# A change to a kernel

A Trainium2 kernel in raw Bass. Each change is traced through the code before it is run; then its result is given, and at the end why.

## The inputs

From the reference program:

~~~python
kernel_name = 'mk_perceiver_d2_seqx_r8_4ee57b'
~~~

The reference program's inputs, by name, type and shape:

~~~text
x: float32 [16, 64, 256]
ctx_512: float32 [16, 128, 64]
L0_xattn_Wq: float32 [2048, 256]
L0_xattn_w_kc_q: float32 [16, 128, 192]
L0_xattn_w_kc_kv: float32 [16, 128, 64]
L0_xattn_W_qr: float32 [16, 192, 64]
L0_xattn_W_kr: float32 [16, 64, 64]
L0_xattn_Wo: float32 [256, 2048]
L0_attn_c_attn_w: float32 [256, 768]
L0_attn_c_attn_b: float32 [768]
L0_attn_c_proj_w: float32 [256, 256]
L0_attn_c_proj_b: float32 [256]
L0_attn_cam_gate: float32 [128]
L0_attn_cam_w0: float32 [1]
L0_attn_cam_w1: float32 [1]
L0_ffn_w_gate: float32 [1024, 256]
L0_ffn_w_up: float32 [1024, 256]
L0_ffn_w_down: float32 [256, 1024]
L0_ffn_ln_weight: float32 [1024]
L1_xattn_Wq: float32 [2048, 256]
L1_xattn_w_kc_q: float32 [16, 128, 192]
L1_xattn_w_kc_kv: float32 [16, 128, 64]
L1_xattn_W_qr: float32 [16, 192, 64]
L1_xattn_W_kr: float32 [16, 64, 64]
L1_xattn_Wo: float32 [256, 2048]
L1_attn_W_Q: float32 [16, 256, 128]
L1_attn_b_Q: float32 [16, 128]
L1_attn_W_K: float32 [16, 256, 128]
L1_attn_b_K: float32 [16, 128]
L1_attn_W_V: float32 [16, 256, 128]
L1_attn_b_V: float32 [16, 128]
L1_attn_W_O: float32 [16, 128, 256]
L1_attn_b_O: float32 [256]
L1_ffn_w_gating: float32 [2, 256, 1024]
L1_ffn_w_linear: float32 [1024, 256]
~~~

## The kernel

This version passes the check below. Parts that the changes do not touch are left out, as marked.

~~~python
from contextlib import ExitStack
import numpy as np
import concourse.bass as bass
from concourse import mybir
ALU = mybir.AluOpType
ACT = mybir.ActivationFunctionType
AX = mybir.AxisListType
F32 = mybir.dt.float32
F16 = mybir.dt.float16
BF16 = mybir.dt.bfloat16
F8 = mybir.dt.float8e4
P = 128
B, S, D = 16, 64, 256
L, DC, DCQ, R, K = 128, 64, 192, 64, 128
# ... lines 15 to 18 left out
TH = TILES // 2
BH = B // 2
# ... lines 21 to 31 left out
def wait(eng, sem, value):
    if isinstance(value, int) and value <= 0:
        return
    eng.wait_ge(sem, value)
# ... lines 36 to 38 left out
def accumulate(nc, out, factors):
    last = len(factors) - 1
    for n, (lhs, rhs) in enumerate(factors):
        mm = nc.tensor.matmul(out, lhs, rhs, start=(n == 0), stop=(n == last))
    return mm
def split_factors(hi, lo, other_hi, other_lo):
    return [(hi, other_hi), (hi, other_lo), (lo, other_hi)]
def normalise_steps(nc, g, tag, first_bank=6, store=None, groups=((0, TH), (TH, TILES))):
    m = g.m
    moments_done, rstd_done = g.sem(f"{tag}_moments"), g.sem(f"{tag}_rstd")
    normed, turned = g.sem(f"{tag}_normed"), g.sem(f"{tag}_turned")
# ... lines 50 to 61 left out
        rows = slice(*groups[q])
# ... lines 63 to 66 left out
        rows = slice(*groups[q])
# ... lines 68 to 70 left out
    def scale(dve, q):
        dve.wait_ge(rstd_done, q + 1)
        for t in range(*groups[q]):
            nc.vector.tensor_scalar(m.all_xn[:, t, :], m.x[:, t, :], m.all_moments[:, t, 0:1],
                                    m.all_rstd[:, t:t + 1], ALU.subtract, ALU.mult).then_inc(normed, 1)
    def transpose(pe, k):
# ... lines 77 to 82 left out
        mm.then_inc(turned, 1)
    def high(act, k):
        act.wait_ge(turned, k + 1)
        if store:
            store(turn[k % 2], k).then_inc(hi_done, 1)
        else:
            nc.scalar.activation(m.xt_hi[:, :, 2 * k:2 * k + 2, :], turn[k % 2], ACT.Copy).then_inc(hi_done, 1)
    def low(dve, k):
        dve.wait_ge(hi_done, k + 1)
        nc.vector.tensor_tensor(m.xt_lo[:, :, 2 * k:2 * k + 2, :], turn[k % 2],
                                m.xt_hi[:, :, 2 * k:2 * k + 2, :], ALU.subtract).then_inc(lo_done, 1)
# ... lines 94 to 117 left out
def rotate_keys_steps(nc, g, own):
# ... lines 119 to 121 left out
    kv_loaded, rotated = g.sem("kv_loaded"), g.sem("kv_rotated")
# ... lines 123 to 127 left out
    def gpsimd(pool):
# ... lines 129 to 132 left out
        for out, first, table in ((m.kv2[:, :, 0, :], kv[:], cos),
                                  (crossed[:, :, 0:hd], kv[:, :, hd:DC], sin[:, :, 0:hd]),
                                  (crossed[:, :, hd:DC], kv[:, :, 0:hd], sin[:, :, hd:DC])):
            nc.gpsimd.tensor_tensor(out=out, in0=first, in1=table, op=ALU.mult).then_inc(rotated, 1)
        pool.wait_ge(rotated, 3)
        nc.gpsimd.tensor_tensor(out=m.kv2[:, :, 0, :], in0=m.kv2[:, :, 0, :], in1=crossed[:],
                                op=ALU.add).then_inc(rotated, 1)
        pool.wait_ge(rotated, 4)
        nc.gpsimd.tensor_scalar(m.kv2[:, :, 1, :], m.kv2[:, :, 0, :], 1.0, None, ALU.mult).then_inc(rotated, 1)
    bank = [g.bank[k][:] for k in (6, 7)]
    def tensor(pe, groups):
        for q in groups:
            pe.wait_ge(rotated, 5)
# ... lines 146 to 150 left out
    def scalar(act, groups):
        for q in groups:
            act.wait_ge(kv_turned, q + 1)
            nc.scalar.activation(m.kvt_hi[:, 4 * q:4 * q + 4, :],
                                 bank[q % 2].rearrange("p (b l) -> p b l", b=4), ACT.Copy).then_inc(kv_hi, 1)
    def vector(dve, groups):
        for q in groups:
            dve.wait_ge(kv_hi, q + 1)
            nc.vector.tensor_tensor(m.kvt_lo[:, 4 * q:4 * q + 4, :],
                                    bank[q % 2].rearrange("p (b l) -> p b l", b=4),
                                    m.kvt_hi[:, 4 * q:4 * q + 4, :], ALU.subtract).then_inc(kv_lo, 1)
# ... lines 162 to 172 left out
def latent_query_steps(nc, g, tag, done, first_bank, products=1):
    m = g.m
    hi_done, lo_done = g.sem(f"{tag}_q_hi"), g.sem(f"{tag}_q_lo")
    HD = P // 2
    def high(act, n, u, half):
        act.wait_ge(done, products * (2 * n + half + 1))
        src = g.bank[first_bank + half][:].rearrange("p (b s) -> p b s", b=BH)
        for e in range(2):
            nc.scalar.activation(m.q_stack[0:HD, half * BH:(half + 1) * BH, 2 * n + e, :],
                                 src[e * HD:(e + 1) * HD], ACT.Copy).then_inc(hi_done, 1)
    def low(dve, n, u, half):
        dve.wait_ge(hi_done, 2 * (2 * n + half) + 2)
        src = g.bank[first_bank + half][:].rearrange("p (b s) -> p b s", b=BH)
        for e in range(2):
            at = (slice(half * BH, (half + 1) * BH), 2 * n + e)
            nc.vector.tensor_tensor(m.q_stack[HD:P, at[0], at[1], :], src[e * HD:(e + 1) * HD],
                                    m.q_stack[0:HD, at[0], at[1], :], ALU.subtract).then_inc(lo_done, 1)
    lat = Fields()
    lat.high, lat.low, lat.hi_done, lat.lo_done = high, low, hi_done, lo_done
    return lat
def prepare_attention_weights(nc, g, own):
# ... lines 194 to 207 left out
    def split(pool):
# ... lines 209 to 211 left out
        nc.gpsimd.tensor_tensor(out=m.attn_w_lo[:], in0=raw[:], in1=m.attn_w_hi[:],
                                op=ALU.subtract).then_inc(stepped, 1)
# ... lines 214 to 219 left out
def ternary_weight_steps(nc, g, own):
# ... lines 221 to 230 left out
    def round_weights(pool):
        count = [0]
        def after(ins):
            count[0] += 1
            ins.then_inc(stepped, 1)
# ... lines 236 to 242 left out
        after(nc.gpsimd.tensor_tensor(out=inverse[:], in0=m.ffn_mean[:], in1=minus_one[:], op=ALU.pow))
# ... lines 244 to 252 left out
def cross_project_plain(nc, g):
    m, a = g.m, g.a
    Q2 = DCQ // 2
    with ExitStack() as own:
        def sb(name, shape, dt):
            return own.enter_context(nc.sbuf_tensor(name, shape, dt))
# ... lines 259 to 266 left out
        a_done, a_kept = g.sem("p0_a_done"), g.sem("p0_a_kept")
# ... lines 268 to 271 left out
        lat = latent_query_steps(nc, g, "p0", q_done, 4)
# ... lines 273 to 276 left out
        LOADS = 6
# ... lines 278 to 309 left out
        def _(pe):
            def multiply_a(n, u, i):
                pe.wait_ge(loaded[u], 16 * LOADS * (i + 1))
                wait(pe, a_kept, n)
# ... lines 314 to 317 left out
                mm.then_inc(a_done, 1)
# ... lines 319 to 324 left out
            def multiply_b(n, u):
                pe.wait_ge(a_kept, n + 1)
# ... lines 327 to 340 left out
            def project(n, u, half):
# ... lines 342 to 345 left out
                factors = []
# ... lines 347 to 349 left out
                accumulate(nc, g.bank[4 + half][:], factors).then_inc(q_done, 1)
# ... lines 351 to 370 left out
        def _(act):
            def keep_a(n):
                act.wait_ge(a_done, n + 1)
                wait(act, b_done, n)
                nc.scalar.activation(fold_a[:], bank_a, ACT.Copy).then_inc(a_kept, 1)
            def keep_o(n):
                act.wait_ge(o_done, n + 1)
                nc.scalar.activation(m.out_mat[:, n, :], bank_o, ACT.Copy).then_inc(o_kept, 1)
            def keep_b(n):
                act.wait_ge(b_done, n + 1)
                wait(act, m_done, n)
                nc.scalar.activation(fold_b[:], bank_b, ACT.Copy).then_inc(b_kept, 1)
            def keep_m(n, u):
                act.wait_ge(m_done, n + 1)
                wait(act, q_done, 2 * (n - 1))
                nc.scalar.activation(fold_hi[u][:], bank_m, ACT.Copy).then_inc(m_hi, 1)
# ... lines 387 to 405 left out
        def _(dve):
            def keep_m(n, u):
                dve.wait_ge(m_hi, n + 1)
                nc.vector.tensor_tensor(fold_lo[u][:], bank_m, fold_hi[u][:],
                                        ALU.subtract).then_inc(m_lo, 1)
# ... lines 411 to 421 left out
def cross_attention(nc, g, tag, load_ahead=None):
    m = g.m
    HP = PAIRS // 2
    with ExitStack() as own:
        def sb(name, shape, dt):
            return own.enter_context(nc.sbuf_tensor(f"{tag}_{name}", shape, dt))
# ... lines 428 to 436 left out
        turned, turn_kept = g.sem(f"{tag}_turned"), g.sem(f"{tag}_turn_kept")
# ... lines 438 to 448 left out
        def tile_loop(eng, step, after=lambda i: None):
# ... lines 450 to 459 left out
        def _(pe):
            def step(i, head, middle, tail):
                for u in range(2):
                    j, b = 2 * i + u, 2 * i + u - 2
                    if middle:
                        for q in range(2):
# ... lines 466 to 470 left out
                            mm.then_inc(turned, 1)
# ... lines 472 to 480 left out
                    if head:
                        for q in range(2):
                            wait(pe, exped, 2 * j + q - 1)
                            for n in range(HP):
                                at = 2 * (q * HP + n)
# ... lines 486 to 489 left out
                    if middle:
# ... lines 491 to 493 left out
                        for e in range(2):
                            mm = nc.tensor.matmul(
                                mix_bank[u][e * DC:(e + 1) * DC, :].rearrange("p (n s) -> p n s", n=PAIRS),
# ... lines 497 to 501 left out
        def _(act):
            def step(i, head, middle, tail):
                for u in range(2):
                    j = 2 * i + u
                    if head:
                        for q in range(2):
                            act.wait_ge(maxed, 2 * j + q + 1)
                            wait(act, turned, 2 * j + q - 3)
# ... lines 510 to 517 left out
        def _(pool):
            def step(i, head, middle, tail):
                for u in range(2):
# ... lines 521 to 524 left out
                    if head:
                        for q in range(2):
                            at = slice(q * HP, (q + 1) * HP)
                            pool.wait_ge(inverted, 2 * j + q + 1)
                            nc.gpsimd.tensor_tensor(
                                out=probs[u][:, at, :], in0=probs[u][:, at, :],
                                in1=inverse[u][:, at].unsqueeze(2).broadcast_to([P, HP, L]),
# ... lines 532 to 535 left out
        def _(dve):
            def invert(j, u):
                for q in range(2):
                    at = slice(q * HP, (q + 1) * HP)
                    dve.wait_ge(exped, 2 * j + q + 1)
                    wait(dve, normed, 2 * j + q - 3)
                    nc.vector.reciprocal(inverse[u][:, at], total[u][:, at]).then_inc(inverted, 1)
            def step(i, head, middle, tail):
                for u in range(2):
                    j, b = 2 * i + u, 2 * i + u - 2
                    if middle:
                        for q in range(2):
                            at = slice(q * HP, (q + 1) * HP)
                            dve.wait_ge(turned, 2 * b + q + 1)
                            wait(dve, mixed, b - 1)
                            nc.vector.tensor_copy(probs_t[u][:, at, :], turn_bank[q]).then_inc(turn_kept, 1)
                    if (head, middle)[u == 0]:
                        invert(j - 1, 1 - u)
                    if head:
                        for q in range(2):
                            at = slice(q * HP, (q + 1) * HP)
                            dve.wait_ge(scored, 2 * j + q + 1)
                            wait(dve, exped, 2 * j + q - 3)
                            nc.vector.tensor_reduce(neg_max[u][:, at], score_bank[q], AX.X, ALU.max,
# ... lines 560 to 584 left out
def self_attention_cam(nc, g):
    m = g.m
    SCALE = 1.0 / float(np.sqrt(D // H))
    with ExitStack() as own:
        def sb(name, shape, dt=F32):
            return own.enter_context(nc.sbuf_tensor(f"sa_{name}", shape, dt))
# ... lines 591 to 608 left out
        turned = [g.sem(f"sa_turned{w}") for w in range(2)]
# ... lines 610 to 639 left out
        def _(pe):
            def turn(w, t):
                pe.wait_ge(normed[w], t + 1)
                wait(pe, turn_kept[w], t)
                nc.tensor.transpose(turn_bank[w], probs[w][:], m.ident[:]).then_inc(turned[w], 1)
            def project_qk(i):
                wait(pe, qk_kept, i)
                for k in range(4):
                    factors = []
                    for c in range(CC):
                        ws = [w[:, c, k * P:(k + 1) * P] for w in (m.attn_w_hi, m.attn_w_lo)]
                        factors += split_factors(*ws, m.xt_hi[:, c, i, :], m.xt_lo[:, c, i, :])
                    mm = accumulate(nc, qk_bank[:, k, :], factors)
                mm.then_inc(qk_done, 1)
            def project_v(i):
                wait(pe, v_kept, i)
                factors = []
                for c in range(CC):
                    ws = [w[:, c, 2 * D:3 * D] for w in (m.attn_w_hi, m.attn_w_lo)]
                    factors += split_factors(m.xt_hi[:, c, i, :], m.xt_lo[:, c, i, :], *ws)
                accumulate(nc, v_bank, factors).then_inc(v_done, 1)
            def step(i, u, head, tail, ahead):
# ... lines 662 to 668 left out
                if tail:
                    pe.wait_ge(cam_kept, t + 1)
                    accumulate(nc, score_bank[1], [(qk[z][:, 0, :], qk[z][:, 2, :]),
# ... lines 672 to 686 left out
                if tail:
# ... lines 688 to 695 left out
                    accumulate(nc, out_bank, [(ctx_t[:, c, :], m.attn_proj[:, c, :])
# ... lines 697 to 701 left out
        def _(act):
# ... lines 703 to 706 left out
            def softmax_exp(w, t):
                act.wait_ge(maxed[w], t + 1)
                wait(act, turned[w], t)
                nc.scalar.activation(probs[w][:], masked[w][:], ACT.Exp, bias=neg_max[w][:], scale=-1.0,
                                     accum_out=total[w][:]).then_inc(exped[w], 1)
            def keep_turned(w, t, used):
                act.wait_ge(turned[w], t + 1)
                wait(act, used, t)
                nc.scalar.activation(probs_t[w][:], turn_bank[w], ACT.Copy).then_inc(turn_kept[w], 1)
            def step(i, u, head, tail, ahead):
# ... lines 717 to 732 left out
                if tail:
                    act.wait_ge(mixed, t + 1)
                    wait(act, out_done, t)
                    nc.scalar.activation(ctx_t[:], mix_bank, ACT.Copy).then_inc(mix_kept, 1)
# ... lines 737 to 797 left out
def ternary_ffn(nc, g):
    m = g.m
    FT, TWOS = FFN // P, TILES // 2
    with ExitStack() as own:
        def sb(name, shape, dt=F32):
            return own.enter_context(nc.sbuf_tensor(f"tf_{name}", shape, dt))
# ... lines 804 to 834 left out
        def _(pool):
            ln.gpsimd(pool)
            for k in range(TWOS):
# ... lines 838 to 841 left out
                rows = slice(2 * k, 2 * k + 2)
# ... lines 843 to 847 left out
        def _(pe):
# ... lines 849 to 856 left out
            def gate_up(t):
                for q in range(2):
                    cols = slice(q * 512, (q + 1) * 512)
                    wait(pe, silued, 2 * (t - 1) + q + 1)
                    accumulate(nc, gate_bank[q], [(x_t[:, c, t, :], m.ffn_w[0][:, c, cols])
                                                  for c in range(CC)]).then_inc(gated, 1)
                    wait(pe, multiplied, 2 * (t - 1) + q + 1)
                    accumulate(nc, up_bank[q], [(x_t[:, c, t, :], m.ffn_w[1][:, c, cols])
                                                for c in range(CC)]).then_inc(upped, 1)
            def down(t):
# ... lines 867 to 874 left out
                accumulate(nc, down_bank[t % 2], [(h_t[t % 2][:, c, :], m.ffn_w[2][:, c, :])
# ... lines 876 to 888 left out
        def _(act):
            def keep_x(q):
                act.wait_ge(x_turned, q + 1)
                nc.scalar.activation(x_t[:, :, q * TH:(q + 1) * TH, :], x_bank, ACT.Copy).then_inc(x_kept, 1)
# ... lines 893 to 898 left out
            def keep_h(t):
                act.wait_ge(h_turned, t + 1)
                wait(act, down_done, t - 1)
                nc.scalar.activation(h_t[t % 2][:], h_bank, ACT.Copy).then_inc(h_kept, 1)
# ... lines 903 to 918 left out
        def _(dve):
            def round_rows(q):
                rows = slice(q * TH, (q + 1) * TH)
# ... lines 922 to 937 left out
                nc.vector.tensor_scalar(x_int[:, rows, :], rounded[:, rows, :], ROUND, QUANT_MAX,
                                        ALU.subtract, ALU.min).then_inc(x_ready, 1)
# ... lines 940 to 946 left out
            def mean_squares(k):
                rows = slice(2 * k, 2 * k + 2)
# ... lines 949 to 955 left out
            def round_h(k):
                rows, u = slice(2 * k, 2 * k + 2), k % 2
# ... lines 958 to 979 left out
                nc.vector.tensor_scalar(h_int[u][:], h[u][:], ROUND, QUANT_MAX,
                                        ALU.subtract, ALU.min).then_inc(h_ready, 1)
# ... lines 982 to 1004 left out
            round_h(TWOS - 1)
            for t in range(TILES - 4, TILES):
                add(t)
def load_rotary_pair(nc, g, eng, n, u):
    m = g.m
    for dst, name in ((m.wq, "l1_wq"), (m.wkcq1, "l1_wkcq"), (m.wqr1, "l1_wqr"), (m.wkr, "l1_wkr"),
                      (m.wkv, "l1_wkv"), (m.wo, "l1_wo")):
        eng.dma_start(dst[u][:], g.a[name][n]).then_inc(g.r1_loaded[u], 16)
def cross_project_rotary(nc, g):
    m, a = g.m, g.a
# ... lines 1015 to 1036 stand in the diff
        q_hi, q_lo = g.sem("r1_q_hi"), g.sem("r1_q_lo")
        big_bank = [g.bank[k][:] for k in (0, 1, 2)]
        g_bank = [g.bank[3 + c][:, 0:2 * DCQ].rearrange("p (w h f) -> p w h f", w=2, h=2) for c in range(CC)]
        a_bank = g.bank[5][:, 0:2 * NCH * DC].rearrange("p (w c d) -> p w c d", w=2, c=NCH)
        o_bank = g.bank[5][:].rearrange("p (e n) -> p e n", e=2)
        latent_bank = [g.bank[6], g.bank[7]]
        LOADS, HD = 6, P // 2
        A_PARTS = ((0, 0, 96, 0, 0), (0, 96, 32, 1, 0), (1, 0, 64, 1, 32), (1, 64, 64, 2, 0),
                   (2, 0, 32, 2, 64), (2, 32, 32, 3, 0), (2, 64, 64, 3, 32))
        KEPT = ((0, 0, 96, 0), (0, 96, 32, 1), (2, 0, 32, 0), (2, 32, 32, 1), (2, 64, 64, 1))
        ln = normalise_steps(nc, g, "ln1")
        block = own.enter_context(nc.Block())
        STEPS = NCH * UNITS
        PER_QUAD = 2 * NCH
# ... lines 1051 to 1063 stand in the diff
            sp.dma_start(table_b[:], a["qtable_b"]).then_inc(tables, 16)
            for n in range(2, PAIRS):
                sp.wait_ge(g_done, n - 1)
                sp.wait_ge(a_done, n // 2)
                sp.wait_ge(o_done, n // 2)
                load_rotary_pair(nc, g, sp, n, n % 2)
        @block.tensor
        def _(pe):
            def multiply_g(quad, e):
                n = 2 * quad + e
                pe.wait_ge(loaded[e], 16 * LOADS * (quad + 1))
# ... lines 1075 to 1081 left out
            def multiply_a(quad):
                for e in range(2):
                    pe.wait_ge(loaded[e], 16 * LOADS * (quad + 1))
                wait(pe, o_kept, quad)
                for w in range(2):
                    for c, p0, rows, h, f0 in A_PARTS:
                        at = w * HALF + f0
                        mm = nc.tensor.matmul(a_bank[p0:p0 + rows, w, c, :], wqr[h // 2][:, h % 2, at:at + rows],
                                              wkr[h // 2][:, h % 2, :], start=True, stop=True)
                mm.then_inc(a_done, 1)
            def multiply_o(quad):
                pe.wait_ge(a_kept, quad + 1)
                for e in range(2):
                    for h in range(2):
                        mm = nc.tensor.matmul(o_bank[h * DC:(h + 1) * DC, e, :], wkv[e][:, h, :],
                                              wo[e][:, h, :], start=True, stop=True)
                mm.then_inc(o_done, 1)
            def big(k, w):
                unit, c = k // NCH, ORDER[k % NCH]
                quad, half = unit // 2, unit % 2
                if quad == 0 and k % NCH == 0 and w == 0:
                    pe.wait_ge(ln.ready, (half + 1) * ln.ready_count // 2)
                if half == 0 and k % NCH == 0 and w == 0:
                    pe.wait_ge(g_lo, 2 * quad + 2)
                index = 2 * k + w
                wait(pe, multiplied, index - 2)
                factors = []
                for q in range(CC):
                    xs = [x[:, q, half * TH:(half + 1) * TH, :] for x in (m.xt_hi, m.xt_lo)]
                    ws = [t[quad % 2][:, q, w, c * P:(c + 1) * P] for t in (big_hi, big_lo)]
                    factors += split_factors(*ws, *xs)
                accumulate(nc, big_bank[index % 3], factors).then_inc(big_done, 1)
            def fold(k):
                unit, c = k // NCH, ORDER[k % NCH]
# ... lines 1116 to 1137 stand in the diff
            multiply_o(0)
            ln.tensor(pe)
# ... lines 1140 to 1147 stand in the diff
                        multiply_g(quad + 1, place // 2)
                    if place == 3:
# ... lines 1150 to 1156 stand in the diff
            def keep_g(quad, e):
                n = 2 * quad + e
                act.wait_ge(g_done, n + 1)
                wait(act, big_done, 2 * PER_QUAD * (quad - 1))
                for c in range(CC):
                    nc.scalar.activation(
                        big_hi[quad % 2][:, c, :, e * DCQ:(e + 1) * DCQ].rearrange("p w (h f) -> p w h f", h=2),
                        g_bank[c], ACT.Copy).then_inc(g_hi, 1)
            def keep_a(quad):
                v = quad % 2
# ... lines 1167 to 1178 stand in the diff
            def high(unit, side):
                act.wait_ge(folded, NCH * (unit + 1))
                n, half = 2 * (unit // 2) + side, unit % 2
                src = latent_bank[side][:].rearrange("p (b s) -> p b s", b=BH)
                for e in range(2):
                    nc.scalar.activation(m.q_stack[0:HD, half * BH:(half + 1) * BH, 2 * n + e, :],
                                         src[e * HD:(e + 1) * HD], ACT.Copy).then_inc(q_hi, 1)
            for e in range(2):
                keep_g(0, e)
            keep_a(0)
            keep_o(0)
# ... lines 1190 to 1196 stand in the diff
                    if place in (0, 2):
                        keep_g(quad + 1, place // 2)
                    if place == 3:
# ... lines 1200 to 1205 stand in the diff
        def _(dve):
            def keep_g(quad, e):
                n = 2 * quad + e
                at = slice(e * DCQ, (e + 1) * DCQ)
                for c in range(CC):
                    dve.wait_ge(g_hi, CC * n + c + 1)
                    lo, hi = (t[quad % 2][:, c, :, at].rearrange("p w (h f) -> p w h f", h=2)
# ... lines 1213 to 1218 stand in the diff
                dve.wait_ge(big_done, index + 1)
                wait(dve, rotated, k - 1)
                src = big_bank[index % 3].rearrange("p (b s) -> p b s", b=BH).unsqueeze(1)\
                    .broadcast_to([P, 2, BH, S])
                nc.vector.tensor_tensor(
                    (times_a, times_b)[w][k % 2][:].rearrange("p t (b s) -> p t b s", b=BH), src,
                    (table_a, table_b)[w][:, c].unsqueeze(2).broadcast_to([P, 2, BH, S]),
                    ALU.mult).then_inc(multiplied, 1)
            def low(unit, side):
                n, half = 2 * (unit // 2) + side, unit % 2
                dve.wait_ge(q_hi, 2 * (2 * unit + side) + 2)
                src = latent_bank[side][:].rearrange("p (b s) -> p b s", b=BH)
                for e in range(2):
                    at = (slice(half * BH, (half + 1) * BH), 2 * n + e)
                    nc.vector.tensor_tensor(m.q_stack[HD:P, at[0], at[1], :], src[e * HD:(e + 1) * HD],
                                            m.q_stack[0:HD, at[0], at[1], :], ALU.subtract).then_inc(q_lo, 1)
            for q in range(2):
                ln.statistics(dve, q)
            for q in range(2):
                ln.scale(dve, q)
# ... lines 1239 to 1255 stand in the diff
    m, a = g.m, g.a
    for v in range(2):
        eng.dma_start(m.ra_raw[v][:], a["l1_attn_w"][v]).then_inc(g.ra_loaded[v], 16)
        eng.dma_start(m.ra_bias[v][:], a["l1_attn_b"][v]).then_inc(g.ra_bias_loaded[v], 16)
        eng.dma_start(m.ra_v_bias[v][:], a["l1_attn_bv"][v]).then_inc(g.ra_v_bias_loaded[v], 16)
    for dst, name in ((m.ra_cos, "rcos"), (m.ra_sin, "rsin"), (m.ra_mask, "causal_mask")):
        eng.dma_start(dst[:], a[name]).then_inc(g.ra_tables, 16)
    eng.dma_start(m.ra_out_bias[:], a["l1_attn_bo"].rearrange("(a n) -> a n", a=1).broadcast_to([P, D]))\
        .then_inc(g.ra_tables, 16)
    eng.dma_start(m.ra_wo[:], a["l1_attn_wo"]).then_inc(g.ra_wo_loaded, 16)
def self_attention_rotary(nc, g):
    m, a = g.m, g.a
    SCALE = 1.0 / float(np.sqrt(P))
    HD = P // 2
    with ExitStack() as own:
        def sb(name, shape, dt=F32):
            return own.enter_context(nc.sbuf_tensor(f"ra_{name}", shape, dt))
        raw, bias, v_bias, wo = m.ra_raw, m.ra_bias, m.ra_v_bias, m.ra_wo
        cos, sin, mask, out_bias = m.ra_cos, m.ra_sin, m.ra_mask, m.ra_out_bias
        w_hi = [sb(f"w_hi{v}", [P, 3, CC, P], F16) for v in range(2)]
        w_lo = [sb(f"w_lo{v}", [P, 3, CC, P], F16) for v in range(2)]
# ... lines 1277 to 1282 left out
        z_hi = [sb(f"z_hi{f}", [P, TH, P], F16) for f in range(2)]
        z_lo = [sb(f"z_lo{f}", [P, TH, P], F16) for f in range(2)]
        wo_hi, wo_lo = sb("wo_hi", [P, H, D], F16), sb("wo_lo", [P, H, D], F16)
# ... lines 1286 to 1295 left out
        turned, turn_kept = g.sem("ra_turned"), g.sem("ra_turn_kept")
# ... lines 1297 to 1307 left out
        UNITS = 2 * H
# ... lines 1309 to 1350 left out
        def _(pool):
            def split_low(h, v):
                pool.wait_ge(w_high, h + 1)
                nc.gpsimd.tensor_tensor(out=w_lo[v][:], in0=raw[v][:], in1=w_hi[v][:],
                                        op=ALU.subtract).then_inc(w_split, 1)
# ... lines 1356 to 1360 left out
            def step(n, f, i):
# ... lines 1362 to 1376 left out
                if isinstance(n, int) and n < 4:
                    heads = slice(n * HQ, (n + 1) * HQ)
                    pool.wait_ge(wo_high, n + 1)
                    nc.gpsimd.tensor_tensor(out=wo_lo[:, heads, :], in0=wo[:, heads, :], in1=wo_hi[:, heads, :],
                                            op=ALU.subtract).then_inc(wo_low, 1)
            unit_loop(pool, step)
        @block.tensor
        def _(pe):
            def project_to(n, v, rows, k):
                wait(pe, crossing, 2 * n + k - 1)
                factors = []
                for c in range(CC):
                    xs = [x[:, c, rows, :] for x in (m.xt_hi, m.xt_lo)]
                    factors += split_factors(w_hi[v][:, k, c, :], w_lo[v][:, k, c, :], *xs)
                accumulate(nc, qk_bank[k][:], factors).then_inc(qk_done, 1)
            def step(n, f, i):
                project, score, mix, out = stages(n)
                e, v = f % 2, f // 2
                rows = slice(e * TH, (e + 1) * TH)
# ... lines 1396 to 1408 left out
                if mix:
# ... lines 1410 to 1413 left out
                    mm.then_inc(turned, 1)
                if out:
# ... lines 1416 to 1418 left out
                    for q in range(2):
                        wait(pe, added, 2 * (n - 4) + q + 1)
                        for t in range(2):
                            mm = accumulate(nc, out_bank[q][:, t, :], split_factors(
# ... lines 1423 to 1425 left out
                if project:
                    wait(pe, v_kept, n)
                    for t in range(TH):
                        factors = []
                        for c in range(CC):
                            xs = [x[:, c, e * TH + t, :] for x in (m.xt_hi, m.xt_lo)]
                            factors += split_factors(*xs, w_hi[v][:, 2, c, :], w_lo[v][:, 2, c, :])
                        mm = accumulate(nc, v_bank[:, t, :], factors)
# ... lines 1434 to 1447 left out
        def _(act):
            def split_high(h, v, trips):
                act.wait_ge(loaded[v], 16 * trips)
                wait(act, v_done, 2 * (h - 1))
                nc.scalar.activation(w_hi[v][:], raw[v][:], ACT.Copy).then_inc(w_high, 1)
            def step(n, f, i):
# ... lines 1454 to 1458 left out
                if mix:
                    act.wait_ge(turned, n - 1)
                    wait(act, mixed, n - 2)
                    nc.scalar.activation(probs_t[:], turn_bank, ACT.Copy).then_inc(turn_kept, 1)
                if score:
                    act.wait_ge(maxed, n)
                    wait(act, turned, n - 2)
                    for t in range(TH):
                        ins = nc.scalar.activation(probs[1 - e][:, t, :], masked[1 - e][:, t, :], ACT.Exp,
                                                   bias=neg_max[1 - e][:, t:t + 1], scale=-1.0,
                                                   accum_out=total[1 - e][:, t:t + 1])
                    ins.then_inc(exped, 1)
                if project:
                    act.wait_ge(v_done, n + 1)
                    wait(act, mixed, n - 3)
                    nc.scalar.activation(v_sb[f][:], v_bank, ACT.Copy).then_inc(v_kept, 1)
# ... lines 1475 to 1481 left out
                if isinstance(n, int) and n < 4:
                    act.wait_ge(g.ra_wo_loaded, 16)
                    heads = slice(n * HQ, (n + 1) * HQ)
                    nc.scalar.activation(wo_hi[:, heads, :], wo[:, heads, :], ACT.Copy).then_inc(wo_high, 1)
# ... lines 1486 to 1488 left out
        def _(dve):
            def rope(n, e, v, i, k):
# ... lines 1491 to 1495 left out
                for dst, lo, out_lo, table, rows in (
                        (direct[e][k], 0, 0, cos, P), (crossed[k], HD, 0, sin, HD),
                        (crossed[k], 0, HD, sin, HD)):
                    ins = nc.vector.scalar_tensor_tensor(
# ... lines 1500 to 1503 left out
                ins.then_inc(crossing, 1)
            def step(n, f, i):
# ... lines 1506 to 1509 left out
                if score:
                    for t in range(TH):
# ... lines 1512 to 1516 left out
                        ins = nc.vector.tensor_tensor_reduce(
# ... lines 1518 to 1520 left out
                    ins.then_inc(maxed, 1)
                if project:
                    rope(n, e, v, i, 1)
                if out:
                    u = 1 - e
                    for q in range(2):
                        dve.wait_ge(biased, 1)
                        dve.wait_ge(out_done, 2 * (n - 3) + q + 1)
                        at = slice(u * TH + 2 * q, u * TH + 2 * q + 2)
                        wait(dve, added, 2 * (n - 4) + q + 1)
                        nc.vector.tensor_tensor(m.x[:, at, :], m.x[:, at, :], out_bank[q],
# ... lines 1532 to 1536 left out
                if mix:
                    dve.wait_ge(z_high, n - 1)
                    nc.vector.scalar_tensor_tensor(z_lo[e][:], mix_bank.rearrange("p (t n) -> p t n", t=TH),
                                                   v_bias[((f + 2) % 4) // 2][:], z_hi[e][:],
                                                   ALU.add, ALU.subtract).then_inc(mix_kept, 1)
            dve.wait_ge(tables, 64)
            unit_loop(dve, step)
def gated_ffn_fp8(nc, g):
    m, a = g.m, g.a
    FT = FFN // P
    with ExitStack() as own:
        def sb(name, shape, dt=F32):
            return own.enter_context(nc.sbuf_tensor(f"gf_{name}", shape, dt))
# ... lines 1550 to 1563 left out
        def store_x8(turn, k):
            return nc.scalar.activation(x8[:, :, 2 * k:2 * k + 2, :], turn, ACT.Copy, saturate=False)
# ... lines 1566 to 1589 left out
        def _(pe):
            def step(i, u):
                v = 1 - u
                if has(i, 0):
                    for q in range(2):
                        cols = slice(q * 512, (q + 1) * 512)
                        wait(pe, gate_kept, 2 * (i - 1) + q + 1)
                        accumulate(nc, gate_bank[q], [(x8[:, c, i, :], w8[0][:, c, cols])
                                                      for c in range(CC)]).then_inc(gated, 1)
                        wait(pe, up_kept, 2 * (i - 1) + q + 1)
                        accumulate(nc, up_bank[q], [(x8[:, c, i, :], w8[1][:, c, cols])
                                                    for c in range(CC)]).then_inc(upped, 1)
                if has(i, 3):
                    pe.wait_ge(h_kept, i - 2)
                    wait(pe, down_kept, i - 3)
                    accumulate(nc, down_bank, [(h8[v][:, c, :], w8[2][:, c, :])
# ... lines 1606 to 1618 left out
        def _(act):
            def step(i, u):
                v = 1 - u
                if has(i, 0):
                    for q in range(2):
                        act.wait_ge(upped, 2 * i + q + 1)
                        wait(act, multiplied, 2 * (i - 2) + q + 1)
                        nc.scalar.activation(up[u][:, q, :], up_bank[q], ACT.Copy).then_inc(up_kept, 1)
# ... lines 1627 to 1629 left out
                if has(i, 3):
                    act.wait_ge(down_done, i - 2)
                    wait(act, added, i - 4)
                    nc.scalar.activation(down[v][:], down_bank, ACT.Copy).then_inc(down_kept, 1)
            for k in range(3):
                act.wait_ge(g.gf_loaded, 48)
                nc.scalar.activation(w8[k][:].rearrange("p a b -> p (a b)"), m.gf_raw[:, k, :], ACT.Copy,
# ... lines 1637 to 1666 left out
def build_program(nc, a):
    with ExitStack() as ctx:
        def sb(name, shape, dt=F32):
            return ctx.enter_context(nc.sbuf_tensor(name, shape, dt))
        bank = [ctx.enter_context(nc.psum_tensor(f"bank{k}", [P, 512], F32)) for k in range(8)]
        m = Fields()
        m.x = sb("x_res", [P, TILES, D])
        m.xt_hi, m.xt_lo = sb("xt_hi", [P, CC, TILES, P], F16), sb("xt_lo", [P, CC, TILES, P], F16)
        m.kcos, m.ksin = sb("kcos_sb", [P, DC]), sb("ksin_sb", [P, DC])
        m.ident, m.ident_h = sb("ident_sb", [P, P]), sb("ident_h_sb", [P, P], BF16)
        m.minus_half = sb("minus_half", [P, 1])
        m.kv2 = sb("kv2", [P, B, 2, DC])
        m.kvt_hi, m.kvt_lo = sb("kvt_hi", [P, B, L], F16), sb("kvt_lo", [P, B, L], F16)
# ... lines 1680 to 1683 left out
        m.wkr = [sb(f"wkr{u}", [R, 2, DC]) for u in range(2)]
        m.wkv = [sb(f"wkv{u}", [P, 2, DC]) for u in range(2)]
# ... lines 1686 to 1691 left out
        def sem(name):
            layer_sems.append(nc.alloc_semaphore(name=name))
            return layer_sems[-1]
        g.sem = sem
# ... lines 1696 to 1703 left out
        with ExitStack() as layer:
# ... lines 1705 to 1707 left out
            m.attn_w_hi, m.attn_w_lo = lb("attn_w_hi", [P, CC, 3 * D], F16), lb("attn_w_lo", [P, CC, 3 * D], F16)
# ... lines 1709 to 1716 left out
            m.q_stack = layer.enter_context(nc.sbuf_tensor("l0_q_stack", [P, B, H, S], F16))
# ... lines 1718 to 1729 left out
        with ExitStack() as layer:
            m.q_stack = layer.enter_context(nc.sbuf_tensor("l1_q_stack", [P, B, H, S], F16))
# ... lines 1732 to 1737 left out
def shape_tables():
# ... lines 1739 to 1741 left out
    half = DC // 2
    block = np.arange(P) // S
    pair_mask = np.where(block[:, None] == block[None, :], 0.0, -1e30).astype(np.float32)
    kv = np.repeat(angles(L, DC), 2, axis=1)
# ... lines 1746 to 1768 left out
def laid_out(inputs):
# ... lines 1770 to 1779 left out
    put("l0_wkr", w["W_kr"].reshape(*n2, DC, R).transpose(0, 3, 1, 2))
    put("l0_wkv", w["w_kc_kv"].reshape(*n2, K, DC).transpose(0, 2, 1, 3))
# ... lines 1782 to 1826 left out
~~~

## The check

Each version is built for the chip and then run in the instruction-level simulator with its race detector on. The run must end, and the outputs must be finite and agree with the reference within bounds. A version can fail by a data race, a semaphore race, a deadlock, NaN or inf, wrong values, a read of memory that it has not written, or a refusal by the build. The simulator fills memory that was never written with NaN and refuses most reads of bytes that still belong to an earlier tile. The race detector takes semaphore waits and drains, with what follows from them, as order. Queue order serves between TensorE's matmuls and transposes, except in the row-tile case below; on another engine it does not order a compute instruction's write after an earlier compute instruction's read, whatever the distance. It also counts as data races, when nothing orders them, two engines on one PSUM bank and 32-partition quadrant, reads included; two matmuls from different row tiles of one tiling mode into one bank and quadrant; and two Pool instructions in which different Q7 cores both read or both write the same 16 partitions, the cores being counted from each operand's start partition. A wait on an engine's compute instruction covers its earlier compute instructions. Most reads of SBUF or PSUM bytes last written under another tensor's name are refused, padding included.

## Change 1, to the kernel above

~~~diff
--- before.py
+++ after.py
@@ -1015,22 +1015,28 @@
     QUADS, NCH, HALF = PAIRS // 2, 3, DCQ // 2
     UNITS = 2 * QUADS
     ORDER = (0, 2, 1)
+    LAG = 3
     with ExitStack() as own:
         def sb(name, shape, dt=F32):
             return own.enter_context(nc.sbuf_tensor(f"r1_{name}", shape, dt))
         wq, wkcq, wqr, wkr, wkv, wo = m.wq, m.wkcq1, m.wqr1, m.wkr, m.wkv, m.wo
         big_hi = [sb(f"big_hi{v}", [P, CC, 2, NCH * P], F16) for v in range(2)]
         big_lo = [sb(f"big_lo{v}", [P, CC, 2, NCH * P], F16) for v in range(2)]
-        fold_outer = [sb(f"fold_outer{v}", [P, 2, 2, P]) for v in range(2)]
-        fold_inner = [sb(f"fold_inner{v}", [P, 2, DC]) for v in range(2)]
+        outer_hi = [sb(f"outer_hi{v}", [P, 2, 2, P], F16) for v in range(2)]
+        outer_lo = [sb(f"outer_lo{v}", [P, 2, 2, P], F16) for v in range(2)]
+        inner_hi = [sb(f"inner_hi{v}", [P, 2, DC], F16) for v in range(2)]
+        inner_lo = [sb(f"inner_lo{v}", [P, 2, DC], F16) for v in range(2)]
         times_a = [sb(f"times_a{r}", [P, 2, TH * P]) for r in range(2)]
         times_b = [sb(f"times_b{r}", [P, 2, TH * P]) for r in range(2)]
-        turned = [sb(f"turned{r}", [P, 2, TH * P]) for r in range(3)]
+        turned = [sb(f"turned{r}", [P, 2, TH * P]) for r in range(2)]
+        turned_hi = [sb(f"turned_hi{r}", [P, 2, TH * P], F16) for r in range(LAG + 1)]
+        turned_lo = [sb(f"turned_lo{r}", [P, 2, TH * P], F16) for r in range(LAG + 1)]
         table_a, table_b = sb("table_a", [P, NCH, 2, S]), sb("table_b", [P, NCH, 2, S])
         loaded = g.r1_loaded
         tables, cleared = g.sem("r1_tables"), g.sem("r1_cleared")
         g_done, g_hi, g_lo = g.sem("r1_g_done"), g.sem("r1_g_hi"), g.sem("r1_g_lo")
-        a_done, a_kept = g.sem("r1_a_done"), g.sem("r1_a_kept")
+        a_done, a_hi, a_kept = g.sem("r1_a_done"), g.sem("r1_a_hi"), g.sem("r1_a_kept")
+        turned_high, turned_low = g.sem("r1_turned_high"), g.sem("r1_turned_low")
         o_done, o_kept = g.sem("r1_o_done"), g.sem("r1_o_kept")
         big_done, multiplied, rotated = g.sem("r1_big_done"), g.sem("r1_multiplied"), g.sem("r1_rotated")
         folded = g.sem("r1_folded")
@@ -1051,13 +1057,22 @@
         @block.gpsimd
         def _(pool):
             for v in range(2):
-                nc.gpsimd.memset(fold_outer[v][:], 0.0).then_inc(cleared, 1)
+                for outer in (outer_hi[v], outer_lo[v]):
+                    nc.gpsimd.memset(outer[:], 0.0).then_inc(cleared, 1)
             ln.gpsimd(pool)
+            def low(k):
+                pool.wait_ge(turned_high, k + 1)
+                r = k % (LAG + 1)
+                nc.gpsimd.tensor_tensor(out=turned_lo[r][:], in0=turned[k % 2][:], in1=turned_hi[r][:],
+                                        op=ALU.subtract).then_inc(turned_low, 1)
             for k in range(STEPS):
                 pool.wait_ge(multiplied, 2 * k + 2)
-                wait(pool, folded, k - 2)
-                nc.gpsimd.tensor_tensor(out=turned[k % 3][:], in0=times_a[k % 2][:], in1=times_b[k % 2][:],
+                wait(pool, turned_low, k - 1)
+                nc.gpsimd.tensor_tensor(out=turned[k % 2][:], in0=times_a[k % 2][:], in1=times_b[k % 2][:],
                                         op=ALU.add).then_inc(rotated, 1)
+                if k:
+                    low(k - 1)
+            low(STEPS - 1)
         @block.sync
         def _(sp):
             sp.dma_start(table_a[:], a["qtable_a"]).then_inc(tables, 16)
@@ -1116,22 +1131,25 @@
                 v = unit // 2 % 2
                 if unit % 2 == 0 and k % NCH == 0:
                     pe.wait_ge(a_kept, unit // 2 + 1)
-                pe.wait_ge(rotated, k + 1)
+                pe.wait_ge(turned_low, k + 1)
+                r = k % (LAG + 1)
                 if c == 1:
                     for w in range(2):
-                        for e in range(2):
-                            rows, cols = slice(e * HD, (e + 1) * HD), slice((1 - e) * HD, (2 - e) * HD)
-                            mm = nc.tensor.matmul(latent_bank[e][cols, :], fold_inner[v][rows, w, :],
-                                                  turned[k % 3][rows, w, :], start=False, stop=(w == 1),
-                                                  skip_group_check=True)
-                    mm.then_inc(folded, 1)
+                        for x, y in ((inner_hi, turned_hi), (inner_lo, turned_hi), (inner_hi, turned_lo)):
+                            for e in range(2):
+                                rows, cols = slice(e * HD, (e + 1) * HD), slice((1 - e) * HD, (2 - e) * HD)
+                                mm = nc.tensor.matmul(latent_bank[e][cols, :], x[v][rows, w, :], y[r][rows, w, :],
+                                                      start=False, stop=(w == 1 and y is turned_lo),
+                                                      skip_group_check=True)
                 else:
                     e = c // 2
                     wait(pe, q_lo, 4 * unit - 2 + 2 * e)
+                    factors = []
                     for w in range(2):
-                        mm = nc.tensor.matmul(latent_bank[e][:], fold_outer[v][:, w, e, :], turned[k % 3][:, w, :],
-                                              start=(w == 0), stop=(w == 1))
-                    mm.then_inc(folded, 1)
+                        factors += split_factors(outer_hi[v][:, w, e, :], outer_lo[v][:, w, e, :],
+                                                 turned_hi[r][:, w, :], turned_lo[r][:, w, :])
+                    mm = accumulate(nc, latent_bank[e][:], factors)
+                mm.then_inc(folded, 1)
             for e in range(2):
                 multiply_g(0, e)
             multiply_a(0)
@@ -1140,8 +1158,8 @@
             for k in range(STEPS):
                 quad, place = k // PER_QUAD, k % PER_QUAD
                 big(k, 0)
-                if k >= 2:
-                    fold(k - 2)
+                if k >= LAG:
+                    fold(k - LAG)
                 big(k, 1)
                 if quad + 1 < QUADS:
                     if place in (0, 2):
@@ -1150,7 +1168,7 @@
                         multiply_a(quad + 1)
                     if place == 5:
                         multiply_o(quad + 1)
-            for k in (STEPS - 2, STEPS - 1):
+            for k in range(STEPS - LAG, STEPS):
                 fold(k)
         @block.scalar
         def _(act):
@@ -1167,12 +1185,17 @@
                 act.wait_ge(a_done, quad + 1)
                 wait(act, folded, PER_QUAD * (quad - 1))
                 if quad < 2:
-                    act.wait_ge(cleared, 2)
-                nc.scalar.activation(fold_inner[v][:], a_bank[:, :, 1, :], ACT.Copy)
+                    act.wait_ge(cleared, 4)
+                nc.scalar.activation(inner_hi[v][:], a_bank[:, :, 1, :], ACT.Copy)
                 for c, p0, rows, side in KEPT:
-                    e = nc.scalar.activation(fold_outer[v][p0:p0 + rows, :, c // 2, side * DC:(side + 1) * DC],
+                    e = nc.scalar.activation(outer_hi[v][p0:p0 + rows, :, c // 2, side * DC:(side + 1) * DC],
                                              a_bank[p0:p0 + rows, :, c, :], ACT.Copy)
-                e.then_inc(a_kept, 1)
+                e.then_inc(a_hi, 1)
+            def turn_high(k):
+                act.wait_ge(rotated, k + 1)
+                wait(act, folded, k - LAG)
+                nc.scalar.activation(turned_hi[k % (LAG + 1)][:], turned[k % 2][:],
+                                     ACT.Copy).then_inc(turned_high, 1)
             def keep_o(quad):
                 act.wait_ge(o_done, quad + 1)
                 nc.scalar.activation(m.out_mat[:, 2 * quad:2 * quad + 2, :], o_bank, ACT.Copy).then_inc(o_kept, 1)
@@ -1190,7 +1213,9 @@
             ln.scalar(act)
             for k in range(STEPS):
                 quad, place = k // PER_QUAD, k % PER_QUAD
-                if place % NCH == 1 and k >= NCH:
+                if k:
+                    turn_high(k - 1)
+                if place % NCH == 2 and k >= NCH:
                     for side in range(2):
                         high(k // NCH - 1, side)
                 if quad + 1 < QUADS:
@@ -1200,6 +1225,7 @@
                         keep_a(quad + 1)
                     if place == 5:
                         keep_o(quad + 1)
+            turn_high(STEPS - 1)
             for side in range(2):
                 high(UNITS - 1, side)
         @block.vector
@@ -1213,6 +1239,15 @@
                               for t in (big_lo, big_hi))
                     ins = nc.vector.tensor_tensor(lo, g_bank[c], hi, ALU.subtract)
                 ins.then_inc(g_lo, 1)
+            def keep_a(quad):
+                v = quad % 2
+                dve.wait_ge(a_hi, quad + 1)
+                nc.vector.tensor_tensor(inner_lo[v][:], a_bank[:, :, 1, :], inner_hi[v][:], ALU.subtract)
+                for c, p0, rows, side in KEPT:
+                    at = (slice(p0, p0 + rows), slice(0, 2), c // 2, slice(side * DC, (side + 1) * DC))
+                    ins = nc.vector.tensor_tensor(outer_lo[v][at], a_bank[p0:p0 + rows, :, c, :], outer_hi[v][at],
+                                                  ALU.subtract)
+                ins.then_inc(a_kept, 1)
             def rotate(k, w):
                 c = ORDER[k % NCH]
                 index = 2 * k + w
@@ -1239,17 +1274,20 @@
             for e in range(2):
                 keep_g(0, e)
             ln.lows(dve)
+            keep_a(0)
             dve.wait_ge(tables, 32)
             for k in range(STEPS):
                 quad, place = k // PER_QUAD, k % PER_QUAD
                 rotate(k, 0)
-                if place % NCH == 1 and k >= NCH:
+                if place % NCH == 2 and k >= NCH:
                     low(k // NCH - 1, 0)
                 rotate(k, 1)
-                if place % NCH == 1 and k >= NCH:
+                if place % NCH == 2 and k >= NCH:
                     low(k // NCH - 1, 1)
                 if quad + 1 < QUADS and place in (0, 2):
                     keep_g(quad + 1, place // 2)
+                if quad + 1 < QUADS and place == 3:
+                    keep_a(quad + 1)
             for side in range(2):
                 low(UNITS - 1, side)
 def load_rotary_attention(nc, g, eng):
~~~

### Trace

**Step 1. Hunks in order.**
- Setup: `LAG = 3`. fp32 `fold_outer`/`fold_inner` become F16 pairs `outer_hi/lo`, `inner_hi/lo`. `turned` drops from 3 to 2 slots, and `turned_hi/lo` are added with 4 slots each. New semaphores are `a_hi`, `turned_high`, `turned_low`.
- Pool: four memsets (cleared reaches 4); `low(k)` writes `turned_lo`; the add waits `turned_low` instead of `folded`.
- PE `fold`: three F16 products per w, waits `turned_low`, uses slot `k % 4`; the folds trail by 3 instead of 2.
- ACT `keep_a`: writes only the hi halves and increments `a_hi`. `turn_high` is new. `high` moves to place 2 mod 3.
- DVE: new `keep_a` reads bank 5, writes the lo halves and now owns `a_kept`. `low` moves to place 2 mod 3. `keep_a(0)` stands after `ln.lows(dve)`; later ones at place 3.

**Step 2. Space.** With TH·P = 512, old bytes per partition are 4096 + 1024 + 12288 = 17408. New are 4096 + 1024 + 8192 + 8192 + 8192 = 29696, a growth of 12288. The total needs declarations that are left out, so no sum can be formed; no refusal is shown.

**Step 3. Memsets and zero regions.** Do the uncovered parts of `outer_lo` get zeros before PE reads them? All four tiles are cleared by Pool, ACT waits `act.wait_ge(cleared, 4)` for quads 0 and 1, and DVE waits `a_hi` after that. PE waits `a_kept` after that. The chain is complete. The memsets all start at partition 0, so the same core serves the same partitions each time.

**Step 4. DVE `keep_a` operands.** `tensor_tensor(outer_lo[v][at], a_bank[p0:p0+rows, :, c, :], outer_hi[v][at], ...)` has one PSUM input and one SBUF input, both starting at p0 (0, 96, 0, 32, 64). The Trainium skill allows one tensor input from PSUM for VectorE. Output is F16 in SBUF, [rows, 2, 64]. Legal.

**Step 5. Bank 5 among engines.** ACT reads `a_bank`, then increments `a_hi`; DVE reads only after `dve.wait_ge(a_hi, quad + 1)`; PE's `multiply_o` overwrites bank 5 only after `pe.wait_ge(a_kept, quad + 1)`, from DVE's last instruction. No overlap of two engines there. This does mean that the `a_kept` that `multiply_o(0)` waits for now comes from DVE, where before it came from ACT, so DVE's position matters.

**Step 6. Start-up order by hand.** Can the first `a_kept` arrive?
- PE: `multiply_g(0, 0)`, `multiply_g(0, 1)`, `multiply_a(0)`, `multiply_o(0)`, then `ln.tensor(pe)`.
- ACT: `keep_g(0, e)` twice, `keep_a(0)`, `keep_o(0)`, then `ln.scalar(act)`.
- DVE: `ln.statistics`, `ln.scale`, `keep_g(0, e)` twice, `ln.lows(dve)`, then `keep_a(0)`.

PE reaches `multiply_o(0)` and waits `a_kept >= 1`. The only increment of `a_kept` is now `ins.then_inc(a_kept, 1)` in DVE `keep_a`; ACT's line became `e.then_inc(a_hi, 1)`. DVE `keep_a(0)` is queued behind `ln.lows(dve)`.

What does `ln.lows` wait for? The helper `low(dve, k)` has `dve.wait_ge(hi_done, k + 1)`, so at k = 0 it needs `hi_done >= 1`. That increment is in `high(act, k)`, which first has `act.wait_ge(turned, k + 1)`. `turned` is incremented in `transpose(pe, k)` by `mm.then_inc(turned, 1)`. The wrappers `ln.tensor`, `ln.scalar`, `ln.lows` are in left-out lines, but the printed helpers take `pe`, `act` and `dve`, and the only ln call on the PE queue is `ln.tensor(pe)`, after `multiply_o(0)`.

So PE waits for DVE's `keep_a(0)`; DVE waits in `ln.lows` for `hi_done`; `hi_done` waits for a transpose that PE issues only after `multiply_o(0)`. There is a second closing of the circle: ACT stands in `keep_o(0)` on `act.wait_ge(o_done, 1)`, which PE's `multiply_o(0)` produces, while the highs that DVE needs are in `ln.scalar(act)` behind it.

Could any value already be satisfied? `ln = normalise_steps(nc, g, "ln1")` creates its own semaphores through `g.sem`, and `a_kept` is `g.sem("r1_a_kept")`; both start fresh for the block. In the version before, ACT itself incremented `a_kept` in `keep_a(0)`, so `multiply_o(0)` passed without any of the norm's transposes, highs or lows. No timing lets this circle open: each queue is in program order at its wait. It is a deadlock on every schedule.

**Step 7. The steady loop, briefly.** `turned_hi` slot reuse: `turn_high(4)` waits `folded >= 1`, fold(0) being the last user of slot 0. `turned` slot 0: add k = 2 waits `turned_low >= 1`, so `low(0)`, and through it `turn_high(0)`, has finished reading it. `turned_lo` slot 0: `low(4)` waits `turned_high >= 5`, which follows `folded >= 1`. All ordered.

Place 2: at k = 5, PE runs `fold(2)`, giving `folded = 3`, and ACT's `high(0, side)` waits 3. DVE's `low(0, 0)` waits `q_hi`, fed by that. `big(5, 0)` needs `multiplied >= 8`, met by rotates 0 to 3. Fold(3) at k = 6 waits `q_lo >= 2`, supplied at k = 5. No further circle there.

**Step 8. Fold arithmetic and flags.** For c = 0 and c = 2, `accumulate` issues six products, start only on the first. For c = 1, `start=False` adds onto both banks, last in `ORDER`; bank e receives only row tile e in the 64-row mode. The sums hi·hi + lo·hi + hi·lo match `split_factors`.

**Step 9. Weighing.** The operands, slots and bank order hold. The start-up cycle of step 6 is met before the step loop even begins and does not depend on timing; it rests on the wrappers doing the printed helpers' work, which their names and engines support. The forecast is a hang in `cross_project_rotary`, with PE at `multiply_o(0)`, ACT at `keep_o(0)` and DVE in `ln.lows`.

Verdict before the run: it deadlocks (chance of passing: 3 in 100).

### Result

The version deadlocked.

~~~text
DeadlockException: Deadlock detected!
simulate(): machine quiescent with 62 timeline(s) still parked — deadlock:
  core 0 I-3285: parked on SemWait { wait: SyncWait { sync_type: semaphore, id: 125, ant_name: Some("r1_multiplied"), wait_mode: sem_ge_imm, wait_value: Some(2), wait_reg: None }, receive_overhead_ns: 35 }
  core 0 I-3409: parked on SemWait { wait: SyncWait { sync_type: semaphore, id: 122, ant_name: Some("r1_o_done"), wait_mode: sem_ge_imm, wait_value: Some(1), wait_reg: None }, receive_overhead_ns: 0 }
  core 0 I-3490: parked on SemWait { wait: SyncWait { sync_type: semaphore, id: 119, ant_name: Some("r1_a_kept"), wait_mode: sem_ge_imm, wait_value: Some(1), wait_reg: None }, receive_overhead_ns: 29 }
[cut]
~~~

## Trying a fix

Step 6 found this fault. In the message `r1_a_kept` at wait value 1 is PE in `multiply_o(0)`; `r1_o_done` at 1, numbered between Pool's line and PE's, is SP's `sp.wait_ge(o_done, n // 2)` at n = 2, and `r1_multiplied` at 2 is Pool, both a consequence. DVE's line is not among those shown before the cut. `keep_a(0)` must precede `ln.lows(dve)`.

~~~diff
--- before.py
+++ after.py
@@ -1274,6 +1274,6 @@
             for e in range(2):
                 keep_g(0, e)
+            keep_a(0)
             ln.lows(dve)
-            keep_a(0)
             dve.wait_ge(tables, 32)
             for k in range(STEPS):
~~~

DVE's `keep_a(0)` now needs only `a_hi`, which ACT raises after `multiply_a(0)` and the four memsets, so `multiply_o(0)` and `keep_o(0)` pass before the norm's transposes. Later calls at place 3 precede `multiply_o` at place 5, so the slip does not recur. No count or space changes. What remains is the step loop, which has not yet run: a race there, or the F16 range of the split values, could still fail it; the waits traced by hand close. Chance of passing: 88 in 100.

The patched version passed the check.

The run confirms that moving DVE's `keep_a(0)` ahead of `ln.lows(dve)` cures the deadlock (not run on a chip). The patch adds no wait and gives up no part of the change. ACT's `act.wait_ge(o_done, quad + 1)` in `keep_o(0)` asks for the same value as SP's `sp.wait_ge(o_done, n // 2)` at n = 2, and the message names no engine; ACT's own line is not among those shown before the cut. The cause follows step 6's reading of the left-out `ln` wrappers.

## Why change 1 failed

The deciding rule is queue order: a queue stands at its first unmet wait, and nothing behind it is issued. Before the change, ACT's own `keep_a(0)` incremented `a_kept`, ahead of any part of the norm on that queue. The hang guide in the Trainium skill names an unsatisfiable set of semaphore waits as a cause of hangs, so a chip would hang too (not run).

The trace in hindsight. Step 6 decided it, by listing the start-up order of the three queues. It rested on the left-out wrappers `ln.tensor`, `ln.scalar` and `ln.lows` doing the printed helpers' work; the pass of the patched version, which only moves `keep_a(0)`, supports that reading.

The sizes in step 2 and the counts in step 7 agree on recount. The patched version keeps the slots, operands and fold arithmetic of steps 3 to 8, so the doubts closed there also stand settled for this check.

To carry over. When a completion increment moves from one engine to another, place the new producer in its own queue and follow what stands before it: here the wait it must satisfy also stood, on PE, before the work that the producer's queue was waiting for.
